# A change to a kernel

A Trainium2 kernel in raw Bass. Each change is traced through the code before it is run; then its result is given, and at the end why.

## The inputs

From the reference program:

~~~python
kernel_name = 'mk_macaron_d1_jaxref_r8_7b8864'
_drawn_inputs = setup_inputs
def setup_inputs(seed: int=0):
    np.random.seed(seed)
    _w = jnp.asarray
    def _L0_attn_setup():
        import jax, jax.numpy as jnp
        import numpy as np
        B, S, E, H, G = (2, 256, 256, 16, 4)
        D = E // H
        key = jax.random.key(seed)
        ks = jax.random.split(key, 7)
        scale = 1.0 / np.sqrt(E)
        x = jax.random.normal(ks[0], (B, S, E), dtype=jnp.float32)
        Wq = jax.random.normal(ks[1], (H, E, D), dtype=jnp.float32) * scale
        bq = jax.random.normal(ks[2], (H, D), dtype=jnp.float32) * 0.02
        Wk = jax.random.normal(ks[3], (G, E, D), dtype=jnp.float32) * scale
        bk = jax.random.normal(ks[4], (G, D), dtype=jnp.float32) * 0.02
        Wv = jax.random.normal(ks[5], (G, E, D), dtype=jnp.float32) * scale
        bv = jax.random.normal(ks[6], (G, D), dtype=jnp.float32) * 0.02
        return {'x': x, 'Wq': Wq, 'bq': bq, 'Wk': Wk, 'bk': bk, 'Wv': Wv, 'bv': bv}
    _L0_attn_in = _L0_attn_setup()
    def _L0_ffn_setup():
        import jax, jax.numpy as jnp
        import numpy as np
        H, I, E = (256, 512, 8)
        B, S = (2, 256)
        key = jax.random.key(seed)
        ks = jax.random.split(key, 5)
        scale = 0.02
        return {'hidden_states': jax.random.normal(ks[0], (B, S, H), dtype=jnp.float32), 'router_w': jax.random.normal(ks[1], (H, E), dtype=jnp.float32) * scale, 'gate_w': jax.random.normal(ks[2], (E, H, I), dtype=jnp.float32) * scale, 'up_w': jax.random.normal(ks[3], (E, H, I), dtype=jnp.float32) * scale, 'down_w': jax.random.normal(ks[4], (E, I, H), dtype=jnp.float32) * scale}
    _L0_ffn_in = _L0_ffn_setup()
    _d = {'L0_attn_x': _L0_attn_in['x'], 'L0_attn_Wq': _L0_attn_in['Wq'], 'L0_attn_bq': _L0_attn_in['bq'], 'L0_attn_Wk': _L0_attn_in['Wk'], 'L0_attn_bk': _L0_attn_in['bk'], 'L0_attn_Wv': _L0_attn_in['Wv'], 'L0_attn_bv': _L0_attn_in['bv'], 'L0_ffn_router_w': _L0_ffn_in['router_w'], 'L0_ffn_gate_w': _L0_ffn_in['gate_w'], 'L0_ffn_up_w': _L0_ffn_in['up_w'], 'L0_ffn_down_w': _L0_ffn_in['down_w']}
    _x0 = _d['L0_attn_x']
    _d['L0_attn_x'] = jax.random.normal(jax.random.fold_in(jax.random.key(seed), 1), (8, 256, 256), dtype=_x0.dtype)
    del _x0
    return _d
def setup_inputs(seed=0):
    import zlib
    import numpy as np
    out = dict(_drawn_inputs(seed))
    spreads = {}
    factors = {'L0_attn_bq': 8.0,
     'L0_attn_bk': 8.0,
     'L0_ffn_router_w': 4.376,
     'L0_ffn_gate_w': 4.08,
     'L0_ffn_up_w': 4.045,
     'L0_ffn_down_w': 4.043}
    for name, (base, spread) in spreads.items():
        noise = np.random.default_rng([zlib.crc32(name.encode()), seed]).standard_normal(out[name].shape)
        drawn = base * np.exp(spread * noise) if base else spread * noise
        out[name] = jnp.asarray(drawn.astype(out[name].dtype))
    for name, factor in factors.items():
        out[name] = (out[name] * factor).astype(out[name].dtype)
    return out
~~~

## The kernel

This version passes the check below. Parts that the changes do not touch are left out, as marked.

~~~python
from contextlib import ExitStack
import concourse.bass as bass
import numpy as np
from concourse import mybir
F32 = mybir.dt.float32
BF16 = mybir.dt.bfloat16
I32 = mybir.dt.int32
ALU = mybir.AluOpType
ACT = mybir.ActivationFunctionType
AX = mybir.AxisListType
P = 128
B, S, H = 8, 256, 256
T = B * S
NT = T // P
C = H // P
TB = S // P
NE, I = 8, 512
IC = I // P
# ... lines 19 to 21 left out
SUB = 32
NQ = P // SUB
# ... lines 24 to 28 left out
NH, NG, D = 16, 4, 16
HG = NH // NG
PAD = 2 * T
EPS = 1e-5
RSQRT_MAGIC = float(0x5F3759DF)
NEG = -1e30
Q_PART = (0, 0, 0, 2, 1, 1)
K_PART = (2, 1, 0, 0, 0, 1)
# ... lines 37 to 43 stand in the diff
NV = 11
XG, OB, QB, VB = NE, 4, 3, 4
FIRST_B = (5, 6)
FIRST = 5
STAGE = 8
SIDE = (0, 2)
FINAL = B - 1
NQV = 4
QW = 64
NQB = S // QW
# ... lines 54 to 95 left out
def macaron(nc, x, wq, bq, wkv, bk, bv, router, wall, constf, constb, onerow,
            out):
    with ExitStack() as ctx:
# ... lines 99 to 104 left out
        rows = dram("rows", (T, H))
        x2d = dram("x2d", (T, H))
        ffn_out = [x2d, out]
        W = sb("W", [P, NE * WE])
        xnrT = sb("xnrT", [P, C, S])
        wr = sb("wr", [P, C, NE])
        wrc = sb("wrc", [P, C, NE])
        wq_s = sb("wq_s", [P, C, NH * D])
        wkv_s = sb("wkv_s", [P, C, 2 * NG * D])
        bq_s = sb("bq_s", [P, 2])
        bk_s = sb("bk_s", [NG * D, 1])
        bv_s = sb("bv_s", [P, NG * D])
# ... lines 117 to 154 left out
        JV = sb("JV", [P, 2 * 3 * S], BF16)
# ... lines 156 to 161 left out
        half = QB * NH * S // 2
        full = QB * (NH + NG) * S // 2
        shapes = (("xt", (NT, H)), ("q32", (NQB, 2, QW)), ("qr", (NQB, 2, QW)), ("qp", (2, 3, S)), ("xn", (2, TB, H)),
                  ("xnT", (2, C, S)), ("PT", (2, 3 * 512)))
# ... lines 166 to 173 left out
        xt, q32, qr, xn, xnT, PT = (views[name] for name in ("xt", "q32", "qr", "xn", "xnT", "PT"))
        PTf = PT.rearrange("p a b -> p (a b)")
        qp = views["qp"].rearrange("p a b c -> p (a b c)").bitcast(BF16).rearrange(
            "p (r k i m q) -> p r k i m q", r=2, k=3, i=NQB, m=2)
# ... lines 178 to 180 left out
        def part(at, *shape):
# ... lines 182 to 188 left out
        xT, used = part(0, 2, C, P)
        xs, used = part(used, 2, H)
        sil, used = part(used, 2, I)
        hT, used = part(used, 2, IC, P)
        ob, used = part(used, OB, H)
        xg, used = part((QB - 1) * NH * S // 2, XG, H)
        k32 = sb("k32", [NG * D, S])
        kr = sb("kr", [NG * D, S])
        vT = sb("vT", [P, S])
        kp = JV[0:NG * D, 0:2 * 3 * S].rearrange("p (r k s) -> p r k s", r=2, k=3)
        Qs = area[:, 0:half].bitcast(BF16).rearrange("p (r h i n) -> p r h i n", r=QB, h=NH // 2, i=NQB)
        Ks = area[:, half:full].bitcast(BF16).rearrange("p (r h s) -> p r h s", r=QB, h=NG)
        V = sb("V", [P, VB, TB, NG, 2 * D])
        mxa = sb("mxa", [P, 2, NH // 2, NQB])
        nmx = sb("nmx", [P, NH // 2, NQB], BF16)
        mT = sb("mT", [NH // 2 * NQB, P], BF16)
# ... lines 205 to 207 left out
        OT = sb("OT", [P, 2, S])
        own = xnrT
        rc = sb("rc", [P, TB, HG])
        at = sb("at", [P, TB, HG * D])
        bank = [ctx.enter_context(nc.psum_tensor(f"bank{i}", [P, 512], F32)) for i in range(8)]
# ... lines 213 to 226 left out
        s_aw = sem("s_aw")
        s_w = [sem(f"s_w{e}") for e in range(NE)]
        s_const = sem("s_const")
# ... lines 230 to 232 left out
        s_st = [sem(f"s_st{k}") for k in range(3)]
# ... lines 234 to 236 left out
        s_xs = [sem(f"s_xs{k}") for k in range(3)]
# ... lines 238 to 257 left out
        f_s = [[sem(f"f_s{l}_{i}") for i in range(OB)] for l in range(2)]
# ... lines 259 to 267 left out
        f_o = [sem(f"f_o{l}") for l in range(2)]
        a_q = sem("a_q")
        a_kv = sem("a_kv")
        a_q32 = sem("a_q32")
        a_k32 = sem("a_k32")
        a_v = sem("a_v")
        a_vt = sem("a_vt")
        a_vp = sem("a_vp")
        a_qh = sem("a_qh")
        a_qr = sem("a_qr")
        a_qm = sem("a_qm")
        a_ql = sem("a_ql")
        a_qs = [sem(f"a_qs{i}") for i in range(QB)]
# ... lines 281 to 285 left out
        a_mq = [sem(f"a_mq{i}") for i in range(QB)]
        a_st = sem("a_st")
# ... lines 288 to 301 left out
        def tiles(k, i):
            b0, b1 = LN_GROUPS[k][i]
            return TB * b0, TB * b1
        def ln_sums(k, t, seen):
            if t % TB == 0:
                nc.vector.wait_ge(s_x[t // TB], 16 * (k + 1))
            nc.vector.bn_stats(bn[:, t, :], xt[:, t, :]).then_inc(dve, 1)
            seen[0] += 1
        def ln_stats(k, i, seen):
            t0, t1 = tiles(k, i)
            nc.vector.wait_ge(dve, seen[0])
            for t in range(t0, t1):
                nc.vector.bn_aggr(mv[:, t, :], bn[:, t, :]).then_inc(dve, 1)
            seen[0] += t1 - t0
            nc.vector.wait_ge(dve, seen[0])
            link(nc.vector.tensor_scalar(ve[:, t0:t1], mv[:, t0:t1, 1], EPS, None, ALU.add), seen)
            link(nc.vector.tensor_scalar(hv[:, t0:t1], ve[:, t0:t1].bitcast(I32), 1, None,
                                         ALU.arith_shift_right), seen)
            nc.vector.tensor_scalar(rs[:, t0:t1], hv[:, t0:t1], -1.0, RSQRT_MAGIC,
                                    ALU.mult, ALU.add).then_inc(s_st[k], 1)
# ... lines 322 to 332 left out
        def newton(v, r, n, done, seen, steps=range(3)):
# ... lines 334 to 342 left out
        def newton_dve(v, r, n, done, seen, beside=()):
# ... lines 344 to 361 left out
        def ln_newton(k, i, seen, eng=nc.gpsimd):
            t0, t1 = tiles(k, i)
            v, r, n = ve[:, t0:t1], rsf[:, t0:t1], nw[:, t0:t1]
            eng.wait_ge(s_st[k], i + 1)
            if eng is nc.gpsimd:
# ... lines 367 to 401 left out
        def round_guess(b, seen):
            nc.vector.wait_ge(dve, seen[0])
            nc.vector.tensor_scalar(of_round(rs[:], b), of_round(hv[:], b), -1.0, RSQRT_MAGIC,
                                    ALU.mult, ALU.add).then_inc(s_st[2], 1)
# ... lines 406 to 408 left out
        def round_newton(b, seen, *part):
            eng, steps = (nc.vector, newton_dve) if b == FINAL else (nc.gpsimd, newton)
            eng.wait_ge(s_st[2], b + 1)
            steps(of_round(ve[:], b), of_round(rsf, b), of_round(nw[:], b), s_rs[2], seen, *part)
# ... lines 413 to 418 left out
        def ln_apply(b, eng=nc.vector, which=range(TB)):
            done, n = (s_rs[1], 1 + (b >= 1) + (b >= 2)) if b < 5 else (s_rs[2], b - 4)
            eng.wait_ge(done, n)
            if b >= 2:
                eng.wait_ge(s_xp[1], b - 1)
                eng.wait_ge(s_xn, TB * b)
            for i in which:
                t = TB * b + i
                eng.tensor_scalar(xn[:, b % 2, i, :], xt[:, t, :], mv[:, t, 0:1], rsf[:, t:t + 1],
                                  ALU.subtract, ALU.mult).then_inc(s_xn, 1)
        def ln_transpose(k, b, ps):
            if k == 0:
                nc.tensor.wait_ge(s_x[b], 16)
            elif k == 1:
                nc.tensor.wait_ge(s_xn, TB * (b + 1))
            else:
                nc.tensor.wait_ge(a_x3, NG * (b + 1))
            src = xn[:, b % 2] if k == 1 else xt[:, TB * b:TB * b + TB]
            o = ps[:].rearrange("p (c s) -> p c s", c=C)
            for i in range(TB):
                for c in range(C):
                    last = nc.tensor.transpose(o[:, c, i * P:(i + 1) * P],
                                               src[:, i, c * P:(c + 1) * P], ident)
            last.then_inc(s_xp[k], 1)
        def ln_evacuate(k, b, ps):
            nc.scalar.wait_ge(s_xp[k], b + 1)
            dst = xnT[:, b % 2] if k < 2 else xnrT[:]
            nc.scalar.copy(dst, ps[:].rearrange("p (c s) -> p c s", c=C)).then_inc(s_xs[k], 1)
# ... lines 447 to 458 left out
        def logits_first(b):
            pe = nc.tensor
            pe.wait_ge(s_xs[0], b + 1)
# ... lines 462 to 470 left out
        def logits(b, ps):
            pe = nc.tensor
            pe.wait_ge(s_xs[2], b + 1)
# ... lines 474 to 482 left out
        def route_scale(l, phase):
            v = nc.vector
            t0, t1 = PHASE_TILES[phase]
            if l == 0:
                v.wait_ge(s_lp[0], t1 // TB)
                v.wait_ge(s_rs[0], phase + 1)
                raw = bank[(4, 3)[phase]][:, t0 * NE:t1 * NE].rearrange("p (t e) -> p t e", e=NE)
            else:
                v.wait_ge(s_ls, t1 // TB)
                v.wait_ge(s_rs[2], (t1 // TB + 1, FINAL + 1)[phase])
                raw = lg[:, t0:t1]
            v.tensor_tensor(sg[:, t0:t1], raw, rsf[:, t0:t1].unsqueeze(2).to_broadcast([P, t1 - t0, NE]),
                            ALU.mult).then_inc(s_sg[l], 1)
        def route_exp(l, phase):
            a = nc.scalar
            t0, t1 = PHASE_TILES[phase]
            a.wait_ge(s_sg[l], phase + 1)
            a.activation(sg[:, t0:t1], sg[:, t0:t1], ACT.Exp, scale=-1.0).then_inc(s_ex[l], 1)
        def rows_written(eng, phase):
            if phase == 0:
                eng.wait_ge(s_rowa, 16 * BA)
            else:
                eng.wait_ge(s_rowb, 16 * (B - BA))
        def write_rows(eng, b):
            eng.wait_ge(a_x3, NG * (b + 1))
            eng.dma_start(rows[S * b:S * b + S, :].rearrange("(t p) f -> p t f", p=P),
                          xt[:, TB * b:TB * b + TB, :]).then_inc(s_rowa if b < BA else s_rowb, 16)
        def route_choice(l, phase, seen, parts=(0, 1, 2)):
            v = nc.vector
            t0, t1 = PHASE_TILES[phase]
            n = t1 - t0
            sgt, eqt, pmt, payt, prt, valst = (a[:, t0:t1] for a in (sg, eq, pm, pay, pr, vals))
            mxt = payt[:, :, 0]
            desc = cst("desc").unsqueeze(1).to_broadcast([P, n, NE])
            if 0 in parts:
                mark(v.tensor_copy(payt[:, :, 1], mv[:, t0:t1, 0]), seen)
                mark(v.tensor_copy(payt[:, :, 2], rsf[:, t0:t1]), seen)
# ... lines 520 to 523 left out
            if 1 in parts:
# ... lines 525 to 527 left out
                v.tensor_tensor(oh[:, t0:t1], desc, pmt.unsqueeze(2).to_broadcast([P, n, NE]),
                                ALU.is_equal).then_inc(s_oh[l], 1)
            if 2 in parts:
                mark(v.tensor_copy(valst[:, :, 0:2], cstb("toks").rearrange("p (t k) -> p t k", k=2)[:, t0:t1]), seen)
# ... lines 532 to 570 left out
        def rest_places(l, seen, ranks):
# ... lines 572 to 581 left out
            link(v.tensor_scalar(no[:], rem[:, 0, :], float(P), float(SUB - 1 - P), ALU.max, ALU.add), seen)
            link(v.tensor_scalar(no[:], no[:], SUB.bit_length() - 1, None, ALU.arith_shift_right), seen)
# ... lines 584 to 586 left out
            mark(v.scalar_tensor_tensor(out=bt[:, 3, :], in0=bt[:, 0, :], scalar=float(SUB), in1=cst("over"),
# ... lines 588 to 591 left out
            link(v.scalar_tensor_tensor(out=rem[:, 1, :], in0=bt[:, 5, :], scalar=-float(SUB), in1=rem[:, 0, :],
# ... lines 593 to 595 left out
            mark(v.scalar_tensor_tensor(out=bt[:, 6, :], in0=bt[:, 5, :], scalar=float(SUB), in1=cst("end"),
# ... lines 597 to 599 left out
            mark(v.tensor_scalar(bt[:, 7, :], bt[:, 7, :], -float(SUB), float(P), ALU.mult, ALU.add), seen)
# ... lines 601 to 656 left out
        def warm(n=WARM, ps=bank[3]):
            for i in range(n):
                nc.tensor.matmul(ps[:], identb, cstb("mask"), start=True, stop=True)
# ... lines 660 to 705 left out
        def tiles_over(eng, l):
            eng.wait_ge(s_us[l], 3)
            return eng.value_load(eoff[0:1, NO - 1:NO], min_val=0, max_val=NO - 1)
# ... lines 709 to 716 left out
        def scatter(l, j):
            t = tile_of(j)
            nc.gpsimd.indirect_dma_start(
                ffn_out[l], bass.IndirectOffsetOnAxis(ap=sidx[:, bass.ds(t, 1)], axis=0),
                ob[:, j % OB, :], None, bounds_check=T - 1, oob_is_err=False).then_inc(f_s[l][j % OB], 16)
# ... lines 722 to 724 left out
        def scattered(l, n):
            p = nc.gpsimd
            for j in range(n - OB, n):
                p.wait_ge(f_s[l][j % OB], 16 * (j // OB + 1))
            if n < 2 * NE + NO:
                p.wait_ge(f_g[l][n % XG], 16 * (n // XG + 1))
        def further_pool(l, j, used):
            p = nc.gpsimd
            p.wait_ge(f_o[l], j)
# ... lines 734 to 743 left out
        def closing_pool(j):
            p = nc.gpsimd
            for n in range(j - 2 - OB, j - 2):
                p.wait_ge(f_s[0][n % OB], 16 * (n // OB + 1))
            p.memset(fin[:], 0.0).then_inc(s_most, 1)
            p.wait_ge(s_x[0], 32)
            p.wait_ge(f_o[0], j - 1)
            scatter(0, j - 2)
            p.wait_ge(f_o[0], j)
            scatter(0, j - 1)
            scattered(0, j)
        def first_further_pool(j, used):
# ... lines 756 to 759 left out
            with p.If(used > j - NP):
                p.wait_ge(f_o[0], j - 1)
# ... lines 762 to 767 left out
        def zero_rows(p):
            p.memset(zeros, 0.0).then_inc(s_const, 1)
            p.wait_ge(s_const, 3)
            p.wait_ge(s_x[B - 1], 16)
            p.dma_start(x2d[0:S, :].rearrange("(t p) f -> p t f", p=P),
                        zeros.rearrange("p (t f) -> p t f", t=TB)).then_inc(s_zd, 16)
        def ffn_pool(l, seen):
# ... lines 775 to 781 left out
            for j in range(1, NP - 1 if l == 0 else NP):
# ... lines 783 to 788 left out
                p.wait_ge(f_o[l], j)
# ... lines 790 to 828 left out
        def ffn_gate_up(l, j, off):
# ... lines 830 to 834 left out
            for m, done in ((0, f_gp), (1, f_up)):
                ps = bank[2 * m + j % 2]
                for c in range(C):
                    w = (m * C + c) * I
                    if j == MIX:
                        for q in range(NQ):
                            last = pe.matmul(ps[SUB * q:SUB * q + SUB, :], xT[:, j % 2, c, SUB * q:SUB * q + SUB],
                                             stage[:, q, w:w + I], start=(c == 0), stop=(c == C - 1),
                                             tile_position=(0, SUB * q))
                    elif mixed(j):
                        last = pe.matmul(ps[:], xT[:, j % 2, c, :], W[:, bass.ds(off + w, I)],
                                         start=(c == 0), stop=(c == C - 1))
                if not mixed(j):
                    for i in range(IC):
                        for c in range(C):
                            w = off + (m * C + c) * I + i * P
# ... lines 851 to 856 stand in the diff
                pe.wait_ge(f_hs[l], mixed_before(n) + 1)
# ... lines 858 to 873 stand in the diff
        def further_pe(l, j, used, off):
            pe = nc.tensor
            if j == 2 * NE + NO:
                closing_pe(l, j, off)
                return
            with pe.If(used <= j - NP):
                closing_pe(l, j, off)
            with pe.Else():
                at_j = weights_at(j - NP)
                ffn_transpose(l, j)
                if mixed(j - 1):
                    ffn_transpose_hidden(l, j - 1)
                ffn_gate_up(l, j, at_j)
# ... lines 887 to 898 stand in the diff
            for j in range(NP):
                if j == 0:
                    ffn_transpose(l, 0)
                    if l == 0:
                        warm(2, bank[2])
                    else:
                        ln_transpose(2, B - 1, bank[4])
# ... lines 906 to 926 left out
        def ffn_act(l):
            a = nc.scalar
            def copy_tile(n):
# ... lines 930 to 932 left out
                a.copy(xT[:, n % 2], bank[5][:, 0:H].rearrange("p (c s) -> p c s", c=C)).then_inc(f_xs[l], 1)
            def copy_hidden(n):
                a.wait_ge(f_hp[l], mixed_before(n) + 1)
                a.wait_ge(f_y[l], n - 1)
                a.copy(hT[:, n % 2], bank[4][:].rearrange("p (i s) -> p i s", i=IC)).then_inc(f_hs[l], 1)
# ... lines 938 to 955 left out
            for j in range(NP):
                if j == 0:
                    copy_tile(0)
                    if l == 1:
                        ln_evacuate(2, B - 1, bank[4])
# ... lines 961 to 975 left out
            t = tile_of(n)
            v.tensor_scalar(xs[:, n % 2, :], xg[:, n % XG, :], ms[:, 1, t:t + 1], ms[:, 2, t:t + 1],
                            ALU.subtract, ALU.mult).then_inc(f_xl[l], 1)
        def ffn_dve(l, seen):
            v = nc.vector
            def finish(n):
                v.wait_ge(f_y[l], n + 1)
# ... lines 983 to 989 stand in the diff
                v.wait_ge(f_si[l], n + 1)
                v.wait_ge(f_up[l], n + 1)
                if not mixed(n):
                    if n >= 2:
                        v.wait_ge(f_y[l], n - 1)
                    out = hT[:, n % 2].rearrange("p i s -> p (i s)")
# ... lines 996 to 1018 left out
            for j in range(NP):
# ... lines 1020 to 1042 left out
                    rest_onehots(l)
                    rest_values(l, (0,))
                if j == SIDE[l] + 3:
                    rest_values(l, (1, 2, 3))
                if j == SIDE[l] + 4:
                    slots(l, 1, seen, bank[4])
                if j == SIDE[l] + 5:
# ... lines 1050 to 1064 stand in the diff
                last = nc.tensor.matmul(ps[:, 0:S], wkv_s[:, c, :], xnT[:, b % 2, c, :],
                                        start=(c == 0), stop=(c == C - 1))
            last.then_inc(a_kv, 1)
        def a_vt_act(b, ps=bank[6]):
            a = nc.scalar
            a.wait_ge(a_kv, b + 1)
            if b >= 1:
                a.wait_ge(a_vp, b)
            a.copy(vT[NG * D:P], ps[NG * D:P, 0:S]).then_inc(a_vt, 1)
        def a_vt_pe(b, ps=bank[6]):
            nc.tensor.wait_ge(a_vt, b + 1)
            nc.tensor.wait_ge(a_k32, b + 1)
            for i in range(TB):
# ... lines 1078 to 1090 stand in the diff
            a_high_q(b)
            a_high_k(b)
        def a_high_q(b):
            a = nc.scalar
            if b >= 2:
                a.wait_ge(a_qs[(b - 2) % QB], stacks_written(b - 2))
            a.wait_ge(a_q32, b + 1)
            a.copy(qp[:, b % 2, 0], q32[:]).then_inc(a_qh, 1)
        def a_high_k(b):
            a = nc.scalar
            a.wait_ge(a_k32, b + 1)
            a.copy(kp[:, b % 2, 0], k32[:]).then_inc(a_qh, 1)
        def a_split_act3(b):
            a = nc.scalar
            a.wait_ge(a_qr, 2 * b + 1)
            a.copy(qp[:, b % 2, 1], qr[:]).then_inc(a_qm, 1)
            a.wait_ge(a_qr, 2 * b + 2)
            a.copy(kp[:, b % 2, 1], kr[:]).then_inc(a_qm, 1)
        def a_split_dve(b, ps=bank[6]):
            a_split_k(b, ps)
            a_split_v(b, ps)
        def a_split_k(b, ps=bank[6]):
            v = nc.vector
            v.wait_ge(a_kv, b + 1)
            if b >= 1:
                v.wait_ge(a_qr, 2 * b)
            v.tensor_scalar(k32[:], ps[0:NG * D, 0:S], bk_s[:], None, ALU.add).then_inc(a_k32, 1)
        def a_split_v(b, ps=bank[6]):
            v = nc.vector
            v.wait_ge(a_vp, b + 1)
            v.tensor_tensor(V[:, b % VB, :, :, 0:D],
                            ps[:, S:S + TB * NG * D].rearrange("p (t g d) -> p t g d", t=TB, g=NG),
                            bv_s[:].rearrange("p (g d) -> p g d", g=NG).unsqueeze(1).to_broadcast([P, TB, NG, D]),
                            ALU.add).then_inc(a_v, 1)
        def a_split_dve2(b, v=nc.vector):
            a_rest_q(b, v)
            a_rest_k(b, v)
        def a_rest_q(b, v=nc.vector):
            v.wait_ge(a_qh, 2 * b + 1)
            if b >= 1:
                v.wait_ge(a_ql, 2 * b)
            v.tensor_tensor(qr[:], q32[:], qp[:, b % 2, 0], ALU.subtract).then_inc(a_qr, 1)
        def a_rest_k(b, v=nc.vector):
            v.wait_ge(a_qh, 2 * b + 2)
            v.tensor_tensor(kr[:], k32[:], kp[:, b % 2, 0], ALU.subtract).then_inc(a_qr, 1)
        def a_split_dve3(b, v=nc.vector):
            v.wait_ge(a_qm, 2 * b + 1)
# ... lines 1138 to 1158 stand in the diff
            r = b % QB
            sp.wait_ge(a_ms, b + 1)
            sp.dma_start(Qs[KROWS:KROWS + 1, r].rearrange("o h i n -> o (h i n)"), mT[:]).then_inc(a_mq[r], 16)
        def a_max_pe(m, u):
            pe = nc.tensor
            b, g = divmod(m, NG)
            r = b % QB
            if g == 0 and u == 0:
                pe.wait_ge(a_qs[r], stacks_written(b))
# ... lines 1168 to 1172 left out
            for h in range(2):
                for i, at, step in blocks[u]:
                    w = QW * (i + 1)
                    pe.matmul(o[:, h * step + at:h * step + at + w], Qs[0:KROWS, r, 2 * g + h, i, :],
                              Ks[0:KROWS, r, g, 0:w], start=(h == 0 and at == 0), stop=False)
# ... lines 1178 to 1183 left out
        def a_max_dve(m, u):
# ... lines 1185 to 1188 left out
            o = bank[3 + n % 2][:, 0:(2 * S, 2 * S, S)[u]].rearrange("p (h k) -> p h k", h=2)
# ... lines 1190 to 1200 left out
        def a_neg_pe(b):
            pe = nc.tensor
            pe.wait_ge(a_nm, b + 1)
            pe.transpose(bankm[0:NH // 2 * NQB, 0:P], nmx[:].rearrange("p h i -> p (h i)"), identb).then_inc(a_mp, 1)
        def a_neg_copy(b):
            v = nc.vector
            v.wait_ge(a_mp, b + 1)
            if b >= 1:
                v.wait_ge(a_mq[(b - 1) % QB], 16 * ((b - 1) // QB + 1))
            v.tensor_copy(mT[:], bankm[0:NH // 2 * NQB, 0:P]).then_inc(a_ms, 1)
        def a_scores(n, u):
            pe = nc.tensor
            b, g = divmod(n, NG)
            r = b % QB
            if g == 0 and u == 0:
                pe.wait_ge(a_mq[r], 16 * (b // QB + 1))
            if n >= 1:
                pe.wait_ge(a_e, 3 * (n - 1) + u + 1)
            i0, k0 = ((0, 0), (2, 0), (2, P))[u]
            for h in range(2):
                o = bank[u][:, h * S:(h + 1) * S].rearrange("p (m i q) -> p i m q", m=2, i=2)
                last = pe.matmul(o, Ks[0:KROWS + 1, r, g, k0:k0 + P],
                                 Qs[0:KROWS + 1, r, 2 * g + h, i0:i0 + 2].rearrange("p i (m q) -> p i m q", m=2),
                                 start=True, stop=True)
            last.then_inc(a_st, 1)
        def a_exp(n, u):
            a = nc.scalar
            a.wait_ge(a_st, 3 * n + u + 1)
            if u == 0 and n >= 2:
                a.wait_ge(a_o, n - 1)
            a.activation(PT[:, n % 2, u * 512:(u + 1) * 512], bank[u][:], ACT.Exp,
                         scale=D ** -0.5).then_inc(a_e, 1)
# ... lines 1233 to 1239 left out
        def a_values(n):
# ... lines 1241 to 1243 left out
            pe.wait_ge(a_v, b + 1)
            if n >= 1:
                pe.wait_ge(a_os, n)
            c0 = (n % 2) * S
            early = PT[:, n % 2, 0:1024].rearrange("p (u h q) -> p h u q", u=2, h=HG)
            for h in range(HG):
                pe.matmul(bank[5][32 * h:32 * h + 32, c0:c0 + S].rearrange("p (u q) -> p u q", u=2),
                          V[:, b % VB, 0, g, :], early[:, h], start=True, stop=False, tile_position=(0, 32 * h))
            for h in range(HG):
                last = pe.matmul(bank[5][32 * h:32 * h + 32, c0 + P:c0 + S], V[:, b % VB, 1, g, :],
# ... lines 1254 to 1256 left out
        def a_values_copy(n):
# ... lines 1258 to 1261 left out
            a.copy(OT[:, n % 2, :], bank[5][:, (n % 2) * S:(n % 2) * S + S]).then_inc(a_os, 1)
# ... lines 1263 to 1276 left out
        def heads(n):
            return heads_bank(n)[:, 0:S].rearrange("p (t h d) -> p t h d", t=TB, h=HG)
        def a_heads_sum(n, seen):
            nc.vector.wait_ge(a_ot, n + 1)
            mark(nc.vector.reciprocal(rc[:], heads(n)[:, :, :, D]), seen)
        def a_heads_div(n, seen):
            nc.vector.wait_ge(dve, seen[0])
            mark(nc.vector.tensor_tensor(at[:].rearrange("p t (h d) -> p t h d", h=HG), heads(n)[:, :, :, 0:D],
                                         rc[:].unsqueeze(3).to_broadcast([P, TB, HG, D]), ALU.mult), seen)
        def a_heads_add(n, seen):
            b, g = divmod(n, NG)
            nc.vector.wait_ge(dve, seen[0])
            xs = xt[:, TB * b:TB * b + TB, HG * D * g:HG * D * (g + 1)]
            nc.vector.tensor_tensor(xs, xs, at[:], ALU.add).then_inc(a_x3, 1)
        def owners(n):
# ... lines 1292 to 1295 left out
            v.tensor_scalar(own[:, n % 2, P:S], cstb("iota"), float(P), tok, ALU.add, ALU.is_equal).then_inc(s_own, 1)
        def rest_pe(n, first):
            pe = nc.tensor
            pe.wait_ge(s_own, n - (NP - 2) + 1)
            pe.wait_ge(f_o[0], n + 1)
            for i in range(TB):
                last = pe.matmul(bank[0][:, i * H:(i + 1) * H], own[:, n % 2, i * P:(i + 1) * P], ob[:, n % OB, :],
                                 start=first and i == 0, stop=not first and i == TB - 1)
            if not first:
                last.then_inc(s_rest, 1)
        def rest_dve(seen):
            v = nc.vector
            v.wait_ge(s_x[0], 32)
# ... lines 1309 to 1316 stand in the diff
            for b in range(B):
                sp.dma_start(xt[:, TB * b:TB * b + TB, :],
                             x[S * b:S * b + S, :].rearrange("(t p) f -> p t f", p=P)).then_inc(s_x[b], 16)
            def load_expert(e):
                n = WE // 3
                for m in range(3):
                    sp.dma_start(W[:, e * WE + m * n:e * WE + (m + 1) * n],
# ... lines 1324 to 1326 left out
            for e in range(EARLY, NE):
                sp.wait_ge(s_pace, e - EARLY + 1)
                load_expert(e)
            for dst, src in ((wq_s[:], wq.rearrange("(c p) e -> p c e", p=P)),
                             (wkv_s[:], wkv.rearrange("(c p) e -> p c e", p=P)),
                             (bq_s[:], bq), (bk_s[:], bk), (bv_s[:], bv)):
                sp.dma_start(dst, src).then_inc(s_aw, 16)
            sp.wait_ge(s_most, 1)
            sp.wait_ge(f_up[0], MIX + 1)
            for b in range(B):
                if b == 1:
                    sp.wait_ge(s_fin[0], 1)
# ... lines 1339 to 1349 stand in the diff
                if b + 3 < B:
                    a_stack(sp, b + 3)
        @block.gpsimd
        def _(p):
            seen = [0]
            nc.gpsimd.memset(V[:], 0.0).then_inc(s_const, 1)
            p.wait_ge(s_const, 1)
            nc.gpsimd.memset(V[:, :, :, :, D:D + 1], 1.0).then_inc(s_const, 1)
            p.wait_ge(s_const, 2)
            zero_rows(p)
            ffn_pool(0, seen)
            ln_newton(1, 1, seen)
# ... lines 1362 to 1367 stand in the diff
            for n in range(NG * B):
                if n + 1 < NG * B:
                    a_mask(n + 1)
                b, g = divmod(n, NG)
                if g < TB and b + 4 < B:
                    ln_apply(b + 4, p, (g,))
                if g == 2 and b + 3 < B:
                    a_split_dve3(b + 3, p)
# ... lines 1376 to 1385 left out
        def _(a):
# ... lines 1387 to 1389 left out
            for b in range(B):
                if b >= 2:
                    a.wait_ge(s_lp[0], b - 1)
                ln_evacuate(0, b, bank[6 + b % 2])
                if b == BA:
                    route_exp(0, 0)
            route_exp(0, 1)
            ffn_act(0)
            ln_evacuate(1, 0, PRO_T[0])
# ... lines 1399 to 1419 stand in the diff
                b, g = divmod(n, NG)
                more = n + 1 < NG * B
                prep = b + 3 < B
                if more:
                    a_exp(n + 1, 0)
                if prep and g == 1:
                    a_split_act2(b + 3)
# ... lines 1427 to 1431 left out
                if g == 2 and b >= 1:
                    ln_evacuate(2, b - 1, bank[6])
                    write_rows(a, b - 1)
                a_values_copy(n)
                if prep and g == 0:
                    a_split_act(b + 3)
# ... lines 1438 to 1442 left out
                if g == 3 and b + 4 < B:
                    ln_evacuate(1, b + 4, bank[6])
# ... lines 1445 to 1447 left out
        def _(v):
            seen = [0]
            v.memset(R1[:, 0:4, :], 0.0).then_inc(s_zero, 1)
            v.memset(avg, 1.0 / H).then_inc(s_avg, 1)
            for t in range(*tiles(0, 0)):
                ln_sums(0, t, seen)
# ... lines 1454 to 1458 left out
            t0, t1 = tiles(0, 1)
            ln_sums(0, t0, seen)
# ... lines 1461 to 1464 left out
            ln_sums(0, t0 + 1, seen)
            slots(0, 0, seen, bank[1])
            for t in range(t0 + 2, t1):
                ln_sums(0, t, seen)
# ... lines 1469 to 1474 left out
            ffn_dve(0, seen)
            rest_dve(seen)
            for t in range(*tiles(1, 0)):
                ln_sums(1, t, seen)
            ln_stats(1, 0, seen)
            ln_newton(1, 0, seen, v)
            ln_apply(0)
# ... lines 1482 to 1509 stand in the diff
                m = n + NG + 3
                more = m < NG * B
                prep = b + 3 < B
                if g == 1 and prep:
                    a_split_k(b + 3)
                if n >= 2:
# ... lines 1516 to 1522 left out
                if g == 1 and prep:
                    a_split_v(b + 3)
# ... lines 1525 to 1564 left out
        def _(pe):
# ... lines 1566 to 1569 left out
            for b in range(B):
                if b >= 2:
                    pe.wait_ge(s_xs[0], b - 1)
                ln_transpose(0, b, bank[6 + b % 2])
                if b == 0:
                    centre_pe()
                else:
                    logits_first(b - 1)
                if b == BA + 1:
                    pe.wait_ge(s_cb, 16)
                    first_ranks_pe(0, bank[5], bank[1])
                if b == B - 1:
                    first_slots_pe(0, bank[1])
# ... lines 1583 to 1621 stand in the diff
                if n + 1 < NG * B:
                    a_scores(n + 1, 0)
                if m < NG * B:
                    a_max_pe(m, 0)
                if n + 1 < NG * B:
                    a_scores(n + 1, 1)
                if g == 1 and b + 3 < B:
                    a_vt_pe(b + 3)
                if g == 2 and b >= 1:
# ... lines 1631 to 1633 left out
                    ln_transpose(2, b - 1, bank[6])
# ... lines 1635 to 1638 left out
                if n + 1 < NG * B:
                    a_scores(n + 1, 2)
                if g == 1:
                    if b >= 2:
                        pe.wait_ge(s_ls, b - 1)
                    pe.wait_ge(a_v, min(b + 4, B))
# ... lines 1645 to 1649 left out
                if g == 0 and b + 3 < B:
                    if n >= 2:
                        pe.wait_ge(a_x3, n - 1)
                    a_proj_q(b + 3)
                    a_proj_kv(b + 3)
                if g == 0 and b == B - 3:
                    pe.wait_ge(s_ls, b - 1)
                    warm(5, bank[6])
# ... lines 1658 to 1661 left out
                if n >= 1:
                    pe.wait_ge(a_q32, min(b + 4, B))
                    a_heads_pe(n - 1)
                if g == 3 and b + 4 < B:
# ... lines 1666 to 1668 left out
                    ln_transpose(1, b + 4, bank[6])
# ... lines 1670 to 1672 left out
def kernel(**inputs):
# ... lines 1674 to 1678 left out
    wq = a["L0_attn_Wq"].reshape(NH // 2, 2, H, D).transpose(2, 1, 3, 0).reshape(H, -1)
    bq = a["L0_attn_bq"].reshape(NH // 2, 2, D).transpose(1, 2, 0).reshape(2, P)
    arrays = {
        "x": a["L0_attn_x"].reshape(T, H),
        "wq": np.ascontiguousarray(wq),
        "bq": np.ascontiguousarray(bq.T),
        "wkv": np.concatenate([a["L0_attn_Wk"].transpose(1, 2, 0).reshape(H, -1),
                               a["L0_attn_Wv"].transpose(1, 0, 2).reshape(H, -1)], 1),
        "bk": np.ascontiguousarray(a["L0_attn_bk"].T).reshape(NG * D, 1),
        "bv": np.ascontiguousarray(np.broadcast_to(a["L0_attn_bv"].reshape(1, -1), (P, NG * D))),
# ... lines 1689 to 1692 left out
        "onerow": np.ones((1, QB * NG * S), ml_dtypes.bfloat16),
# ... lines 1694 to 1697 left out
    out = nc.dram_tensor("out", (T, H), F32, kind="ExternalOutput").ap()
    macaron(nc, *args, out)
    r = run_bass_kernel_spmd(nc, [arrays], core_ids=[0])
    return r.results[0]["out"].reshape(B, S, H)
~~~

## The check

Each version is built for the chip and then run in the instruction-level simulator with its race detector on. The run must end, and the outputs must be finite and agree with the reference within bounds. A version can fail by a data race, a semaphore race, a deadlock, NaN or inf, wrong values, a read of memory that it has not written, or a refusal by the build. The simulator fills memory that was never written with NaN and refuses most reads of bytes that still belong to an earlier tile.

## Change 1, to the kernel above

~~~diff
--- before.py
+++ after.py
@@ -37,7 +37,9 @@
 KROWS = len(Q_PART) * D
 EARLY = 3
 WARM = 10
+WARM_ARM = 8
 WARM_REST = 6
+DOUBLE = 5
 WARM_FRONT = 7
 WARM_WAIT = 12
 PHASE_TILES = ((0, TA), (TA, NT))
@@ -851,6 +853,8 @@
                             last = pe.matmul(ps[:, i * P:(i + 1) * P], W[:, w:w + P], xT[:, j % 2, c, :],
                                              start=(c == 0), stop=(c == C - 1))
                 last.then_inc(done[l], 1)
+        def down_sum(n):
+            return bank[7 if n >= DOUBLE and n % 2 else 6][:, 0:H]
         def ffn_down(l, n, off):
             pe = nc.tensor
             if mixed(n):
@@ -858,16 +862,17 @@
             else:
                 pe.wait_ge(f_h[l], n + 1)
             if n >= 1:
-                pe.wait_ge(f_o[l], n)
+                pe.wait_ge(f_o[l], n - (n > DOUBLE))
+            y = down_sum(n)
             for i in range(IC):
                 at = 2 * C * I + i * H
                 if n == MIX:
                     for q in range(NQ):
-                        last = pe.matmul(bank[6][SUB * q:SUB * q + SUB, 0:H], hT[:, n % 2, i, SUB * q:SUB * q + SUB],
+                        last = pe.matmul(y[SUB * q:SUB * q + SUB, :], hT[:, n % 2, i, SUB * q:SUB * q + SUB],
                                          stage[:, q, at:at + H], start=(i == 0), stop=(i == IC - 1),
                                          tile_position=(0, SUB * q))
                 else:
-                    last = pe.matmul(bank[6][:, 0:H], hT[:, n % 2, i, :],
+                    last = pe.matmul(y, hT[:, n % 2, i, :],
                                      W[:, bass.ds(off + at, H)] if mixed(n) else W[:, off + at:off + at + H],
                                      start=(i == 0), stop=(i == IC - 1))
             last.then_inc(f_y[l], 1)
@@ -887,12 +892,20 @@
                 ffn_down(l, j - 1, off)
                 further_pe(l, j + 1, used, at_j)
         def closing_pe(l, j, off):
+            pe = nc.tensor
             if mixed(j - 1):
                 ffn_transpose_hidden(l, j - 1)
             ffn_down(l, j - 1, off)
             if l == 0:
                 rest_pe(j - 2, True)
                 rest_pe(j - 1, False)
+                warm(WARM_ARM)
+                pe.wait_ge(s_st[1], 1)
+                warm(WARM_REST)
+                pe.wait_ge(s_aw, 16 * 5)
+                ln_transpose(1, 0, PRO_T[0])
+                a_proj_q(0, PRO_Q[0])
+                a_proj_kv(0, PRO_KV[0])
         def ffn_pe(l):
             pe = nc.tensor
             offs = [(tile_of(j) % NE) * WE for j in range(NP)]
@@ -983,7 +996,7 @@
                 if n >= OB:
                     v.wait_ge(f_s[l][n % OB], 16 * (n // OB))
                 t = tile_of(n)
-                v.scalar_tensor_tensor(out=ob[:, n % OB, :], in0=bank[6][:, 0:H],
+                v.scalar_tensor_tensor(out=ob[:, n % OB, :], in0=down_sum(n),
                                        scalar=ms[:, 0, t:t + 1], in1=xg[:, n % XG, :],
                                        op0=ALU.mult, op1=ALU.add).then_inc(f_o[l], 1)
             def hidden(n):
@@ -1050,15 +1063,14 @@
                     rest_experts(l, seen)
                 if j >= 1:
                     finish(j - 1)
-        def a_proj_q(b, ps=bank[7], halves=(0, 1)):
+        def a_proj_q(b, ps=(bank[7], bank[7]), halves=(0, 1)):
             pe = nc.tensor
             if 0 in halves:
                 pe.wait_ge(s_xs[1], b + 1)
             for m in halves:
                 for c in range(C):
-                    last = pe.matmul(ps[:, m * S:(m + 1) * S], wq_s[:, c, m * P:(m + 1) * P],
+                    last = pe.matmul(ps[m][:, m * S:(m + 1) * S], wq_s[:, c, m * P:(m + 1) * P],
                                      xnT[:, b % 2, c, :], start=(c == 0), stop=(c == C - 1))
-            if 1 in halves:
                 last.then_inc(a_q, 1)
         def a_proj_kv(b, ps=bank[6]):
             for c in range(C):
@@ -1078,13 +1090,13 @@
                 last = nc.tensor.transpose(ps[:, S + i * NG * D:S + (i + 1) * NG * D],
                                            vT[NG * D:P, i * P:(i + 1) * P], ident[NG * D:P, NG * D:P])
             last.then_inc(a_vp, 1)
-        def a_split_act(b, ps=bank[7]):
+        def a_split_act(b, ps=(bank[7], bank[7])):
             a = nc.scalar
-            a.wait_ge(a_q, b + 1)
             if b >= 1:
                 a.wait_ge(a_qr, 2 * b)
             for m in range(2):
-                last = a.activation(q32[:, :, m, :], ps[:, m * S:(m + 1) * S].rearrange("p (i q) -> p i q", i=NQB),
+                a.wait_ge(a_q, 2 * b + (m + 1 if ps[0] is not ps[1] else 2))
+                last = a.activation(q32[:, :, m, :], ps[m][:, m * S:(m + 1) * S].rearrange("p (i q) -> p i q", i=NQB),
                                     ACT.Identity, bias=bq_s[:, m:m + 1])
             last.then_inc(a_q32, 1)
         def a_split_act2(b):
@@ -1138,21 +1150,24 @@
             v.tensor_tensor(qp[:, b % 2, 2], qr[:], qp[:, b % 2, 1], ALU.subtract).then_inc(a_ql, 1)
             v.wait_ge(a_qm, 2 * b + 2)
             v.tensor_tensor(kp[:, b % 2, 2], kr[:], kp[:, b % 2, 1], ALU.subtract).then_inc(a_ql, 1)
-        def a_stack(sp, b, parts=range(3)):
+        def a_stack_q(eng, b, part):
             r = b % QB
-            if b >= QB and 0 in parts:
-                sp.wait_ge(a_st, 3 * NG * (b - QB + 1))
-            for part in parts:
-                ready = (a_qh, a_qm, a_ql)[part]
-                sp.wait_ge(ready, 2 * b + 1)
-                third = qp[:, b % 2, part].rearrange("p i m q -> p (i m q)")
-                for k in [k for k, q in enumerate(Q_PART) if q == part]:
-                    sp.dma_start(Qs[k * D:k * D + D, r].rearrange("d h i n -> d (h i n)"),
-                                 third).then_inc(a_qs[r], 16)
-                sp.wait_ge(ready, 2 * b + 2)
-                third = kp[:, b % 2, part]
-                for k in [k for k, q in enumerate(K_PART) if q == part]:
-                    sp.dma_start(Ks[k * D:k * D + D, r].rearrange("d g s -> d (g s)"), third).then_inc(a_qs[r], 16)
+            if b >= QB and part == 0:
+                eng.wait_ge(a_st, 3 * NG * (b - QB + 1))
+            eng.wait_ge((a_qh, a_qm, a_ql)[part], 2 * b + 1)
+            third = qp[:, b % 2, part].rearrange("p i m q -> p (i m q)")
+            for k in [k for k, q in enumerate(Q_PART) if q == part]:
+                eng.dma_start(Qs[k * D:k * D + D, r].rearrange("d h i n -> d (h i n)"), third).then_inc(a_qs[r], 16)
+        def a_stack_k(eng, b, part):
+            r = b % QB
+            eng.wait_ge((a_qh, a_qm, a_ql)[part], 2 * b + 2)
+            third = kp[:, b % 2, part]
+            for k in [k for k, q in enumerate(K_PART) if q == part]:
+                eng.dma_start(Ks[k * D:k * D + D, r].rearrange("d g s -> d (g s)"), third).then_inc(a_qs[r], 16)
+        def a_stack(sp, b):
+            for part in range(3):
+                a_stack_q(sp, b, part)
+                a_stack_k(sp, b, part)
         def stacks_written(b):
             return 16 * (len(Q_PART) + len(K_PART)) * (b // QB + 1)
         def a_max_row(sp, b):
@@ -1309,8 +1324,8 @@
             v.wait_ge(s_rest, 1)
             first = xt[:, 0:TB, :]
             link(v.tensor_tensor(first, first, bank[0][:].rearrange("p (t f) -> p t f", t=TB), ALU.add), seen)
-        PRO_T = (bank[6], bank[0], bank[6], bank[6])
-        PRO_Q = (bank[7], bank[1], bank[7])
+        PRO_T = (bank[6], bank[0], bank[6], bank[7])
+        PRO_Q = ((bank[7], bank[4]), (bank[1], bank[1]), (bank[7], bank[7]))
         PRO_KV = (bank[5], bank[2], bank[5])
         @block.sync
         def _(sp):
@@ -1339,11 +1354,21 @@
                 sp.dma_start(xt[:, TB * b:TB * b + TB, :],
                              x2d[S * b:S * b + S, :].rearrange("(t p) f -> p t f", p=P)).then_inc(s_x[b], 16)
             sp.dma_start(Ks[KROWS:KROWS + 1].rearrange("o r g s -> o (r g s)"), onerow).then_inc(s_one, 16)
-            a_stack(sp, 0)
-            a_stack(sp, 1)
-            a_stack(sp, 2, (0,))
+            a_stack_q(sp, 0, 0)
+            a_stack_q(sp, 0, 1)
+            a_stack_q(sp, 0, 2)
+            a_stack_k(sp, 0, 2)
+            a_stack_q(sp, 1, 0)
+            a_stack_q(sp, 1, 1)
+            a_stack_k(sp, 1, 1)
+            a_stack_q(sp, 1, 2)
+            a_stack_k(sp, 1, 2)
+            a_stack_q(sp, 2, 0)
             a_max_row(sp, 0)
-            a_stack(sp, 2, (1, 2))
+            a_stack_q(sp, 2, 1)
+            a_stack_k(sp, 2, 1)
+            a_stack_q(sp, 2, 2)
+            a_stack_k(sp, 2, 2)
             for b in range(B):
                 if b + 1 < B:
                     a_max_row(sp, b + 1)
@@ -1362,6 +1387,7 @@
             ln_newton(1, 2, seen)
             a_split_dve2(1, p)
             a_split_dve3(1, p)
+            ln_apply(3, p)
             a_split_dve2(2, p)
             a_split_dve3(2, p)
             a_mask(0)
@@ -1399,21 +1425,25 @@
             a_split_act(0, PRO_Q[0])
             a_high_q(0)
             a_vt_act(0, PRO_KV[0])
-            ln_evacuate(1, 1, PRO_T[1])
             a_high_k(0)
             a_split_act3(0)
+            a_stack_k(a, 0, 0)
+            a_stack_k(a, 0, 1)
+            ln_evacuate(1, 1, PRO_T[1])
             a_split_act(1, PRO_Q[1])
             a_vt_act(1, PRO_KV[1])
             a_high_q(1)
+            a_high_k(1)
             ln_evacuate(1, 2, PRO_T[2])
-            a_high_k(1)
             a_split_act3(1)
+            a_stack_k(a, 1, 0)
             a_split_act(2, PRO_Q[2])
             a_vt_act(2, PRO_KV[2])
             a_high_q(2)
-            ln_evacuate(1, 3, PRO_T[3])
             a_high_k(2)
             a_split_act3(2)
+            a_stack_k(a, 2, 0)
+            ln_evacuate(1, 3, PRO_T[3])
             for u in range(3):
                 a_exp(0, u)
             for n in range(NG * B):
@@ -1482,28 +1512,33 @@
             for t in range(*tiles(1, 1)):
                 ln_sums(1, t, seen)
             ln_stats(1, 1, seen)
-            v.wait_ge(s_const, 2)
-            for t in range(*tiles(1, 2)):
+            t0, t1 = tiles(1, 2)
+            for t in range(t0, t1 - TB):
+                ln_sums(1, t, seen)
+            a_split_k(0, PRO_KV[0])
+            a_rest_q(0)
+            a_rest_k(0)
+            a_split_dve3(0)
+            ln_apply(1)
+            for t in range(t1 - TB, t1):
                 ln_sums(1, t, seen)
             ln_stats(1, 2, seen)
-            ln_apply(1)
-            a_split_k(0, PRO_KV[0])
-            a_rest_q(0)
+            v.wait_ge(s_const, 2)
             a_split_v(0, PRO_KV[0])
-            a_rest_k(0)
-            a_split_dve3(0)
-            ln_apply(2)
             a_split_k(1, PRO_KV[1])
-            a_split_v(1, PRO_KV[1])
-            ln_apply(3)
-            a_split_k(2, PRO_KV[2])
-            a_split_v(2, PRO_KV[2])
             for m in range(NG + 3):
                 for u in range(3):
                     a_max_dve(m, u)
+                    if (m, u) == (0, 0):
+                        ln_apply(2)
+                    if (m, u) == (0, 2):
+                        a_split_v(1, PRO_KV[1])
+                    if (m, u) == (2, 1):
+                        a_split_k(2, PRO_KV[2])
+                    if (m, u) == (3, 0):
+                        a_split_v(2, PRO_KV[2])
                     if (m, u) == (NG - 1, 2):
                         a_neg_dve(0)
-                    if (m, u) == (NG, 0):
                         a_neg_copy(0)
             for n in range(NG * B):
                 b, g = divmod(n, NG)
@@ -1583,39 +1618,39 @@
             logits_first(B - 1)
             warm(WARM_WAIT, bank[2])
             ffn_pe(0)
-            pe.wait_ge(s_aw, 16 * 5)
-            warm(WARM_REST)
-            pe.wait_ge(s_st[1], 1)
-            warm(WARM_REST)
-            ln_transpose(1, 0, PRO_T[0])
-            a_proj_q(0, PRO_Q[0])
-            a_proj_kv(0, PRO_KV[0])
             ln_transpose(1, 1, PRO_T[1])
             a_vt_pe(0, PRO_KV[0])
             a_proj_q(1, PRO_Q[1])
             a_proj_kv(1, PRO_KV[1])
-            ln_transpose(1, 2, PRO_T[2])
-            a_vt_pe(1, PRO_KV[1])
-            pe.wait_ge(a_q32, 1)
-            pe.wait_ge(a_v, 1)
-            pe.wait_ge(a_k32, 1)
-            a_proj_q(2, PRO_Q[2])
-            a_proj_kv(2, PRO_KV[2])
-            pe.wait_ge(s_xs[1], 3)
-            ln_transpose(1, 3, PRO_T[3])
-            a_vt_pe(2, PRO_KV[2])
             pe.wait_ge(s_one, 16)
             for m in range(NG + 3):
                 for u in range(3):
                     a_max_pe(m, u)
-                    if m <= NG + 1:
+                    if (m, u) == (0, 1):
+                        a_vt_pe(1, PRO_KV[1])
+                    if (m, u) == (0, 2):
+                        ln_transpose(1, 2, PRO_T[2])
+                    if (m, u) == (1, 1):
+                        pe.wait_ge(a_q32, 1)
+                        a_proj_q(2, PRO_Q[2], (0,))
+                    if (m, u) == (1, 2):
+                        a_proj_q(2, PRO_Q[2], (1,))
+                    if (m, u) == (2, 0):
+                        pe.wait_ge(a_v, 1)
+                        pe.wait_ge(a_k32, 1)
+                        a_proj_kv(2, PRO_KV[2])
+                    if (m, u) == (2, 2):
+                        a_vt_pe(2, PRO_KV[2])
+                    if m == NG - 1 or m == NG or (m, u) == (NG + 1, 0):
                         warm(1, bank[0])
-                    if (m, u) == (NG, 0):
-                        pe.wait_ge(s_xs[1], 4)
+                    if (m, u) == (NG - 1, 2):
                         a_neg_pe(0)
-                if m == NG + 1:
-                    for u in range(3):
-                        a_scores(0, u)
+                    if (m, u) == (NG, 1):
+                        pe.wait_ge(a_q32, 3)
+                        ln_transpose(1, 3, PRO_T[3])
+                    if (m, u) == (NG + 1, 0):
+                        for i in range(3):
+                            a_scores(0, i)
             for n in range(NG * B):
                 b, g = divmod(n, NG)
                 m = n + NG + 3
~~~

### Trace

1. Hunks, in order.
 - Constants `WARM_ARM = 8`, `DOUBLE = 5`.
 - `down_sum`: odd n from 5 on use bank 7, others bank 6; the wait becomes `f_o >= n - (n > DOUBLE)`.
 - `closing_pe`, l=0: warm-up, `ln_transpose(1, 0)` and the batch 0 projections move in. Banks 3, 6, 7, 4, 5.
 - `finish` reads `down_sum(n)`.
 - `a_proj_q` and `a_split_act`: `ps` becomes a pair; `a_q` rises once per half.
 - `a_stack` splits into `a_stack_q` and `a_stack_k`.
 - `PRO_T` = banks 6,0,6,7; `PRO_Q` = (7,4),(1,1),(7,7).
 - SP: new stack order; some K stacks move to ACT.
 - Pool: takes `ln_apply(3, p)`.
 - ACT, DVE, PE: the prologue is interleaved with the max loop; `a_neg_pe(0)`, `ln_transpose(1, 3)` and `a_scores(0, ·)` move.

2. `down_sum`. Can PE overwrite an unread sum? n=5 (bank 7) waits f_o>=5. n=6 (bank 6) waits 5: `finish(4)`, the last bank 6 reader, is done. n=7 (bank 7) waits 6: `finish(5)` is done. n=8 waits 7, past `finish(6)`. Each wait covers the previous user of its own bank. `finish` still waits f_y>=n+1, and from n=5 on PE and DVE at adjacent n are in different banks. hT is held by `v.wait_ge(f_y[l], n - 1)` for unmixed tiles and by `a.wait_ge(f_y[l], n - 1)` for mixed ones, and ob by f_s. Whether a routing line uses bank 7 at j>=6 is left out; no printed line does: `slots` takes bank 4.

3. `closing_pe`, l=0. Which banks might still be read? `rest_pe(j-1, False)` waits `f_o[0] >= j`, so all sums in banks 6 and 7 are read. Bank 4 (hidden transposes) was copied before f_hs, or, for an unmixed tile, before an earlier mixed tile. Bank 5 was copied before f_xs. Bank 3 (up product) was consumed before the final down product by f_h or the f_hp/f_hs chain. Bank 0 keeps the rest sum; the warm-ups take the default bank 3. `s_rest` is incremented before `pe.wait_ge(s_st[1], 1)`, so DVE can run `rest_dve` and reach `ln_stats(1, 0)`. Each branch runs exactly one closing, so a_q and a_kv rise equally on every path. `PRO_T` and its companions are assigned before the block functions run.

4. `a_q`. Batch b gives two increments, the last being 2b+2. For batch 0 the pair differs: m=0 waits 1 and reads bank 7 while PE writes bank 4; m=1 waits 2. For batch 1 (same bank) m=0 waits 4, both halves. For batch 3 it waits 8. No read meets a write in one bank.

5. Stack counts. The wait is 16·12=192 on a_qs[r]. Q_PART gives 3,2,1 DMAs for parts 0,1,2; K_PART gives 3,2,1. Batch 0: SP does q0,q1,q2,k2 = 7; ACT does k0,k1 = 5. Total 12. Batch 1: SP 3+2+2+1+1=9, ACT 3. Batch 2: SP 3+2+2+1+1=9, ACT 3. Two queues share a semaphore, but 192 needs every one of the twelve, so no partial mix satisfies it. ACT waits on its own a_qh or a_qm before each DMA, so data has landed in kp. The next users of a_qs[0] (batch 3) wait `a_st` >= 12 first.

6. Could ACT's DMA into Ks hit live FFN data? half = 3·16·256/2 = 6144 words; Ks spans 6144 to 7680. xT, xs, sil, hT, ob end at 4096; xg spans 4096 to 6144. No overlap with these buffers. The ones row is partition 96, while the stacks use 0 to 95.

7. kp and qp reuse at batch 2: `a_high_q(2)` waits a_qs[0]>=192 and precedes `a_high_k(2)` and `a_split_act3(2)` on ACT. Pool's `a_split_dve3(2, p)` follows a_qm from there. Closed.

8. Prologue start, checking for a cycle. DVE: sums, `a_split_k(0)` (a_kv 1, from closing), `a_rest_q(0)` (a_qh 1), `a_rest_k(0)` (a_qh 2), `a_split_dve3(0)` (a_qm 1, 2), `ln_apply(1)`. ACT reaches a_qm 2 before `ln_evacuate(1, 1)`, so it does not need `ln_apply(1)` first. PE's transpose 1 then sees s_xn 4. Bank 0 there was read by `rest_dve`, which comes earlier on DVE with its count waited on. `a_vt_pe(0)` has a_vt 1 and a_k32 1. `ln_stats(1, 2)` follows, so Pool's newton of group 2 can run.

9. First max trips. `a_max_pe(0, 0)` waits a_qs[0]=192; all its sources follow from step 8. (0,1) uses bank 4 if the counter alternates 3, 4. Bank 4 held half 1 of Q(0); was it read? The stacks of batch 0 follow a_qh 1, which follows a_q32 1. Yes. DVE after (0,0) runs `ln_apply(2)`: s_rs[1]>=3, s_xp[1]>=1, s_xn>=4, all reachable. PE at (0,2) transposes batch 2 into bank 6, whose batch 0 data was evacuated: `a_proj_q(0)` waited s_xs[1]>=1. `a_vt_pe(1)` at (0,1) needs a_k32 2, issued on DVE before the loop.

10. Pool: `ln_apply(3, p)` waits s_xp[1]>=2 and s_xn>=6. Pool thus starts only after DVE's six increments, so increments of s_xn from two engines stay ordered. mv is ordered through s_st[1]=3, and xt through the same statistics. xn slot 1 was read by transpose 1. `ln_apply(4)` later waits s_xp[1]>=3 and s_xn>=8. Closed.

11. Middle trips. (1,1): `a_proj_q(2, ·, (0,))` waits a_q32>=1 (bank 7) and s_xs[1]>=3. ACT reaches `ln_evacuate(1, 2)` after `a_high_k(1)`, which needs a_k32 2. (2,0): a_v>=1 and a_k32>=1 free bank 5. DVE after (2,1) does `a_split_k(2)`: a_kv 3 and a_qr 4; Pool gives a_qr 4 before `ln_apply(3)`. PE (2,2): `a_vt_pe(2)` needs a_vt 3; ACT gets there through a_qr 4, a_q 6, a_vp 2. DVE (3,0): a_vp 3. No edge points backwards.

12. (3,2): PE waits a_nm, which DVE issues after its own (3,2); then DVE waits a_mp in `a_neg_copy(0)`. PE has already issued that max product. bankm's definition is left out; if it is bank 6, transpose 2 is evacuated by the s_xs[1]>=3 wait, and transpose 3 now lies in bank 7. (4,1): a_q32>=3 frees bank 7, s_xn>=8 comes from Pool. In the main loop `a_proj_q(3)` rewrites bank 7 only after s_xs[1]>=4.

13. (5,0): `a_scores(0, ·)` waits a_mq[0]=16. SP reaches `a_max_row(sp, 0)` after `a_stack_q(sp, 2, 0)` (a_qh 5), from ACT's batch 2 work, which needs only PE (1,2). Bank 0 was evacuated before (s_xs[1]>=2), bank 1 by a_q32>=3. Bank 2: `a_split_v(1)` read it on DVE before a_nm, which PE waited on; the Trainium skill calls VectorE's queue strict FIFO. Bank 5's `a_split_v(2)` precedes a_nm too.

14. `a_max_pe(4, 0)` needs a_qs[1]=192: SP's part 2 of batch 1 follows Pool's `a_split_dve3(1, p)`, which precedes `ln_apply(3, p)`. ACT's K part 0 follows `a_split_act3(1)`. Reachable.

15. Forecast: no fault found. The riskiest access is the second down-product bank with its looser f_o wait, closed by `f_o[l], n - (n > DOUBLE)` together with the parity in `down_sum`. The residual doubt is unseen routing use of bank 7. The version is expected to pass.

Verdict before the run: it passes the check (chance of passing: 84 in 100).

### Result

The version passed the check. It also gave the right result on a Trainium2 chip.

## Why change 1 passed

A near version failed with a data race:

~~~text
PsumBankConflict: PSUM bank conflict (core 0): Activation READ(bank7) and the earlier PE WRITE(bank7) both use PSUM bank 7, partitions 0-31, and nothing orders them: the earlier instruction is PE instruction #561 and engine Activation is only synchronized with PE instructions through #559.
Prior Instruction I-5750 :  PE Matmult out=[dt.float32@bank7_set+256:[[512, 128], [1, 256]]] in=[dt.float32@area_set+15616:[[19456, 128], [1, 256]], dt.float32@wq_s_set+384:[[512, 128], [1, 128]]] start_tensor_calc=False stop_tensor_calc=True tile_size=(128, 128) tile_position=(0, 0)  update:S[a_q]++1
[cut]
~~~

From that version to this one:

~~~diff
--- before.py
+++ after.py
@@ -1064,5 +1064,5 @@
                 if j >= 1:
                     finish(j - 1)
-        def a_proj_q(b, ps=bank[7], halves=(0, 1)):
+        def a_proj_q(b, ps=(bank[7], bank[7]), halves=(0, 1)):
             pe = nc.tensor
             if 0 in halves:
@@ -1070,5 +1070,5 @@
             for m in halves:
                 for c in range(C):
-                    last = pe.matmul(ps[:, m * S:(m + 1) * S], wq_s[:, c, m * P:(m + 1) * P],
+                    last = pe.matmul(ps[m][:, m * S:(m + 1) * S], wq_s[:, c, m * P:(m + 1) * P],
                                      xnT[:, b % 2, c, :], start=(c == 0), stop=(c == C - 1))
                 last.then_inc(a_q, 1)
@@ -1091,11 +1091,11 @@
                                            vT[NG * D:P, i * P:(i + 1) * P], ident[NG * D:P, NG * D:P])
             last.then_inc(a_vp, 1)
-        def a_split_act(b, ps=bank[7]):
+        def a_split_act(b, ps=(bank[7], bank[7])):
             a = nc.scalar
             if b >= 1:
                 a.wait_ge(a_qr, 2 * b)
             for m in range(2):
-                a.wait_ge(a_q, 2 * b + m + 1)
-                last = a.activation(q32[:, :, m, :], ps[:, m * S:(m + 1) * S].rearrange("p (i q) -> p i q", i=NQB),
+                a.wait_ge(a_q, 2 * b + (m + 1 if ps[0] is not ps[1] else 2))
+                last = a.activation(q32[:, :, m, :], ps[m][:, m * S:(m + 1) * S].rearrange("p (i q) -> p i q", i=NQB),
                                     ACT.Identity, bias=bq_s[:, m:m + 1])
             last.then_inc(a_q32, 1)
@@ -1326,5 +1326,5 @@
             link(v.tensor_tensor(first, first, bank[0][:].rearrange("p (t f) -> p t f", t=TB), ALU.add), seen)
         PRO_T = (bank[6], bank[0], bank[6], bank[7])
-        PRO_Q = (bank[7], bank[1], bank[7])
+        PRO_Q = ((bank[7], bank[4]), (bank[1], bank[1]), (bank[7], bank[7]))
         PRO_KV = (bank[5], bank[2], bank[5])
         @block.sync
~~~

The place most easily broken is the Q projection, now counted per half: `last.then_inc(a_q, 1)` runs once for each m, so PE may still write the second half while ACT reads the first. The Trainium skill's PSUM page makes any two engines on one bank and quadrant collide, even at disjoint columns.

The passing version keeps this right with `a.wait_ge(a_q, 2 * b + (m + 1 if ps[0] is not ps[1] else 2))`. Only batch 0 has two banks, `(bank[7], bank[4])`, and reads half 0 after one increment. Every other batch uses one bank and waits for both.

The near version had `PRO_Q = (bank[7], bank[1], bank[7])` and waited `2 * b + m + 1`. Its message shows a PE write to `bank7_set+256`, the second half, with `update:S[a_q]++1`, against an ACT read of bank 7 that is synchronized only through #559. The weight offset `wq_s_set+384` is c=1, m=1: the last matmul of half 1. The read is therefore likely the m=0 activation of `a_split_act`. The message does not name the batch; bank 7 served batches 0 and 2 and, by default, the later ones.

The trace in hindsight. The forecast was right. Step 4 decided it: waits of 1 and 2 for batch 0 on banks 7 and 4, of 4 for batch 1, of 8 for batch 3, recounted and correct; the near run shows that failure.

Step 5's counts hold: for batch 1 SP issues q0, q1, k1, q2, k2 = 3+2+2+1+1 = 9, and ACT k0 = 3, total 12.

Step 13 is false in "which needs only PE (1,2)": on ACT `a_vt_act(2, PRO_KV[2])` stands before `a_high_q(2)` and waits for a_kv 3, which PE raises in `a_proj_kv(2, PRO_KV[2])` at (2,0). PE passes (2,0) before (5,0), so the step's conclusion stands.

Steps 2 and 12 rested on left-out lines (routing use of bank 7, the definition of `bankm`). The pass settles both doubts for the simulator, and the chip run gave the right result too.

To carry over. When a semaphore is made to count halves of a PSUM product, check that the early reader's half lies in another bank or quadrant from the half still being written; where both share a bank and quadrant, let the reader wait for the last increment.
